# A change to a kernel

A Trainium2 kernel in raw Bass. Each change is traced through the code before it is run; then its result is given, and at the end why.

## The inputs

From the reference program:

~~~python
kernel_name = 'mk_gnn_resnorm_d4_gnn_r8_45e1c8'
~~~

The reference program's inputs, by name, type and shape:

~~~text
x: float32 [6250, 128]
src: int32 [106250]
dst: int32 [106250]
L0_gnn_W: float32 [128, 128]
L0_gnn_att_src: float32 [4, 32]
L0_gnn_att_dst: float32 [4, 32]
L0_gnn_bias: float32 [128]
L1_gnn_W1: float32 [128, 128]
L1_gnn_b1: float32 [128]
L1_gnn_W2: float32 [128, 1]
L1_gnn_b2: float32 [1]
L1_gnn_W4: float32 [128, 128]
L1_gnn_b4: float32 [128]
L2_gnn_Wq: float32 [128, 128]
L2_gnn_Wk: float32 [128, 128]
L2_gnn_Wv: float32 [128, 128]
L2_gnn_W_gcn: float32 [128, 128]
L2_gnn_b_gcn: float32 [128]
L2_gnn_W_lin: float32 [128, 128]
L2_gnn_b_lin: float32 [128]
L3_gnn_eps: float32 []
L3_gnn_W1: float32 [128, 128]
L3_gnn_b1: float32 [128]
L3_gnn_g1: float32 [128]
L3_gnn_be1: float32 [128]
L3_gnn_W2: float32 [128, 128]
L3_gnn_b2: float32 [128]
L3_gnn_g2: float32 [128]
L3_gnn_be2: float32 [128]
~~~

## The kernel

This version passes the check below. Parts that the changes do not touch are left out, as marked.

~~~python
import numpy as np
from contextlib import ExitStack
import concourse.bass as bass
from concourse import mybir
P = 128
N = 6250
E = 106250
D = 128
H = 4
HC = D // H
NB = -(-N // P)
LAST = N - (NB - 1) * P
CB = 7
NCH = NB // CB
TILES = -(-E // P)
BT = 4
RB = 4
RT = RB * BT
ITERS = -(-TILES // RT)
IC = -(-(ITERS + 1) * RT // P)
TPAD = IC * P
FULL = E // P
REST = E - FULL * P
SLOPE = 0.2
ALPHA, BETA = 0.6, 0.4
LN_EPS = 1e-5
# ... lines 27 to 38 stand in the diff
AX = mybir.AxisListType
class Chain:
    def __init__(self, eng, sem):
        self.eng, self.sem, self.n, self.i, self.per = eng, sem, 0, None, 0
    def enter(self, i, per):
        self.i, self.per, self.start = i, per, self.n
# ... lines 45 to 47 left out
    def mark(self, ins):
        ins.then_inc(self.sem, 1)
        self.n += 1
    def wait(self):
        self.eng.wait_ge(self.sem, self.n if self.i is None else self.i * self.per + self.n)
# ... lines 53 to 59 stand in the diff
            return ctx.enter_context(nc.sbuf_tensor(name, shape, dt))
        def sem(name):
            return ctx.enter_context(nc.semaphore(name))
        X = sb("X", [P, NB, D])
        AB = sb("AB", [P, NB + 1, WAB])
        sums = sb("sums", [P, NB + 1, WS])
        selfw = sb("selfw", [P, NB, H])
        valid = sb("valid", [P, NB])
        dinv = sb("dinv", [P, NB])
        ABf = AB[:, :, :].rearrange("p b c -> p (b c)")
# ... lines 70 to 88 stand in the diff
        wB = sb("wB", [P, 2 * D])
        wX = sb("wX", [P, 2 * D + 2])
# ... lines 91 to 93 left out
        row = {k: sb(f"row_{k}", [P, D]) for k in ("bias", "b1", "w2", "b4", "blin")}
        col = {k: sb(f"col_{k}", [P, 1]) for k in
# ... lines 96 to 99 left out
        relv = sb("relv", [P, IC, P])
# ... lines 101 to 114 left out
        bank = [ctx.enter_context(nc.psum_tensor(f"bank{i}", [P, 512], F32)) for i in range(8)]
# ... lines 116 to 125 left out
        def chunk(t, c, of=slice(None)):
            return t[:, bass.ds(c * CB, CB), of]
        def table_rows(l, c):
            return table[l].rearrange("(b p) c -> p b c", p=P)[:, bass.ds(c * CB, CB), :]
        def first_blocks(eng, tile, count):
            return nc.values_load_multi_w_load_instructions(
                blk[0:1, bass.ds(tile, count)], engines=[eng.engine], min_val=0, max_val=NB - 1,
                skip_runtime_bounds_check_because="every dst is below N")[1]
# ... lines 134 to 136 left out
            eng.sem_inc(S("gate" + str(eng.engine)[-4:]), 1)
        def normalise(dve, seq, nb, S, k, mask, to=lambda j: res[:, j, :]):
# ... lines 139 to 157 left out
        NORM = 3 * CB + 1
        def prepare():
            def S(name):
                return sem("prep", name)
# ... lines 162 to 180 left out
            with nc.Block() as block:
                @block.sync
                def _(sp):
                    sp.wait_ge(S("filled"), 1)
                    t0 = (IC - 1) * P
                    for v, name in ((dst_t, "dst"), (src_t, "src")):
                        e = a[name]
                        sp.dma_start(v[:, 0:IC - 1, :], e[0:t0 * P].rearrange("(c p e) -> p c e", p=P, e=P)).then_inc(S("idx"), 16)
# ... lines 189 to 201 stand in the diff
                    seq.mark(pool.memset(dst_t[:, IC - 1, :], FAR))
                    seq.mark(pool.memset(src_t[:, IC - 1, :], 0))
                    seq.mark(pool.memset(blk[:, :], 0))
                    seq.link(pool.memset(X[:, NB - 1, :], 0.0))
                    pool.sem_inc(S("filled"), 1)
                    seq.mark(pool.memset(ident[:, :], 0.0))
                    seq.mark(pool.memset(hmask[:, :], 1.0))
# ... lines 209 to 214 stand in the diff
                                                base=0, pattern=[[-1, P]], channel_multiplier=1))
                    seq.mark(pool.affine_select(out=valid[:, NB - 1:NB], in_=valid[:, NB - 1:NB], compare_op=ALU.is_ge,
                                                fill=0.0, base=LAST - 1, pattern=[[0, 1]], channel_multiplier=-1))
                    seq.link(pool.affine_select(out=hmask[:, :], in_=hmask[:, :], compare_op=ALU.is_ge, fill=0.0,
                                                base=0, pattern=[[-HC, H]], channel_multiplier=1))
                    seq.link(pool.affine_select(out=hmask[:, :], in_=hmask[:, :], compare_op=ALU.is_ge, fill=0.0,
                                                base=HC - 1, pattern=[[HC, H]], channel_multiplier=-1))
# ... lines 222 to 228 stand in the diff
                        act.dma_start(to, of).then_inc(S("w"), 16)
                    act.wait_ge(S("w"), 16 * len(loads))
                    act.sem_inc(S("weights"), 1)
                    act.wait_ge(S("wt"), 1)
                    act.activation(W["t"][:, :], bank[4][:, 0:P], ACT.Copy).then_inc(S("wt_sb"), 1)
                    act.activation(W["qT"][:, :], bank[4][:, P:2 * P], ACT.Copy).then_inc(S("wt_sb"), 1)
                    act.activation(W["kT"][:, :], bank[4][:, 2 * P:3 * P], ACT.Copy).then_inc(S("wt_sb"), 1)
# ... lines 236 to 261 left out
                def _(dve):
# ... lines 263 to 267 left out
                    seq.link(dve.tensor_copy(firstf[:, :], firsti[:, :]))
                    seq.mark(dve.tensor_copy(src_f, src_t))
# ... lines 270 to 275 stand in the diff
                    dve.wait_ge(S("weights"), 1)
                    seq.mark(dve.tensor_scalar(att[:, 0:H], hmask[:, :], col["as"][:, :], None, op0=ALU.mult))
                    seq.mark(dve.tensor_scalar(att[:, H:2 * H], hmask[:, :], col["ad"][:, :], None, op0=ALU.mult))
                    seq.link(dve.tensor_scalar(W["gram"][:, :], ones[:, :], col["bg"][:, :], None, op0=ALU.mult))
                    dve.sem_inc(S("att"), 1)
                    for j in range(2 * IC):
                        dve.wait_ge(S("turned"), min(4 * (j // 4) + 4, 2 * IC))
# ... lines 283 to 287 left out
        def project():
            def S(name):
                return sem("proj", name)
            with nc.Block() as block:
                @block.tensor
                def _(pe):
                    pe.sem_inc(S("turned"), 1)
# ... lines 295 to 321 left out
                def _(dve):
# ... lines 323 to 330 left out
                    a_s, a_d = AB[:, 0:NB, D:D + H], AB[:, 0:NB, D + H:D + 2 * H]
# ... lines 332 to 345 left out
                    seq.link(dve.tensor_tensor(own[:, :, :], own[:, :, :], AB[:, 0:NB, D + 2 * H:D + 3 * H], ALU.subtract))
                    dve.sem_inc(S("selfz"), 1)
                @block.sync
# ... lines 349 to 357 stand in the diff
                    in_offset=bass.IndirectOffsetOnAxis(ap=index, axis=0)).then_inc(S(f"landed{q}"), 16)
            for q in range(RB):
                for k in range(BT):
                    gather(q, k, srcI[:, q * BT + k:q * BT + k + 1])
# ... lines 362 to 374 stand in the diff
            act.activation(idx[:, q * BT:(q + 1) * BT], srcI[:, bass.ds(i * RT + (q + RB) * BT, BT)],
                           ACT.Copy).then_inc(S("staged"), 1)
        def mark_nodes(dve, S, tile, k):
            dve.tensor_scalar(onehot[:, k, :], iota[:, :], relF[:, bass.ds(tile, 1)], None,
                              op0=ALU.is_equal).then_inc(S("hot"), 1)
        def add_sums(dve, S, tile, k, block, width):
            dve.wait_ge(S("summed"), tile + 1)
            dve.wait_ge(S("added"), tile + 2)
            to = sums[:, bass.ds(block, 2), 0:width]
            dve.tensor_tensor(to, to, bank[4 + k % 2][:, 0:2 * width].rearrange("p (b c) -> p b c", b=2),
                              ALU.add).then_inc(S("added"), 1)
        def sum_tile(pe, S, tile, k, value, width):
            pe.wait_ge(S("added"), tile + 1)
            for b in range(2):
# ... lines 389 to 486 stand in the diff
            with nc.Block() as block:
                @block.vector
# ... lines 489 to 495 stand in the diff
                        seq.link(dve.tensor_tensor(for_heads, chunk(AB, c, slice(0, D)).rearrange("p b (h c) -> p b h c", h=H),
# ... lines 497 to 502 stand in the diff
                        seq.link(dve.scalar_tensor_tensor(tmp[:, :, :], tmp[:, :, :], 0.0, chunk(X, c), op0=ALU.max, op1=ALU.add))
                        dve.wait_ge(S("turned"), c * CB + 1)
                        dve.wait_ge(S("kept"), c + 1)
                        normalise(dve, seq, CB, S, c + 1, valid[:, bass.ds(c * CB, CB)])
                        dve.sem_inc(S("res"), 1)
                        seq.leave(NCH)
# ... lines 509 to 522 stand in the diff
                    with pe.Fori(0, NCH) as c:
                        pe.wait_ge(S("res"), c + 1)
                        pe.transpose(bank[0][:, 0:P], res[:, 0, :], ident[:, :]).then_inc(S("turned"), 1)
                        for j in range(CB):
                            if j + 1 < CB:
                                t = pe.transpose(bank[(j + 1) % 2][:, 0:P], res[:, j + 1, :], ident[:, :])
                                t.then_inc(S("turned"), 1)
# ... lines 530 to 534 left out
                def _(act):
                    act.sem_inc(S("ab"), 2)
                    with act.Fori(0, NCH) as c:
# ... lines 538 to 542 left out
                        for j in range(CB):
                            act.wait_ge(S("turned"), c * CB + j + 2)
                            act.activation(xT[:, j % 2, :], bank[j % 2][:, 0:P], ACT.Copy).then_inc(S("xT"), 1)
                            if j:
                                to_ab(j - 1)
                        to_ab(CB - 1)
                @block.sync
# ... lines 550 to 558 stand in the diff
                return sem("e1", name)
# ... lines 560 to 651 stand in the diff
            with nc.Block() as block:
# ... lines 653 to 660 stand in the diff
                        seq.enter(c, 5 + NORM + 1)
                        def per_node(t):
                            return t.unsqueeze(2).broadcast_to([P, CB, D]) if len(t.shape) == 2 else t.broadcast_to([P, CB, D])
                        r4 = chunk(AB, c, slice(D, 2 * D))
                        seq.link(dve.scalar_tensor_tensor(tmp[:, :, :], chunk(sums, c, slice(D, D + 1)).broadcast_to([P, CB, D]), 1.0, chunk(X, c),
# ... lines 666 to 672 stand in the diff
                        dve.wait_ge(S("kept"), c + 1)
                        normalise(dve, seq, CB, S, c + 1, valid[:, bass.ds(c * CB, CB)])
                        dve.sem_inc(S("res"), 1)
                        seq.link(dve.tensor_tensor(r4, res[:, :, :], dinv[:, bass.ds(c * CB, CB)].unsqueeze(2).broadcast_to([P, CB, D]), ALU.mult))
                        dve.sem_inc(S("scaled"), 1)
                        seq.leave(NCH)
                @block.gpsimd
                def _(pool):
                    pool.sem_inc(S("kept"), 1)
                    with pool.Fori(0, NCH) as c:
                        pool.wait_ge(S("sums_used"), c + 1)
                        pool.tensor_copy(chunk(sums, c), zeros(CB, WS)).then_inc(S("cleared"), 1)
                        pool.wait_ge(S("res"), c + 1)
                        pool.tensor_copy(chunk(X, c), res[:, :, :]).then_inc(S("kept"), 1)
                    pool.wait_ge(S("kept"), NCH + 1)
                    pool.wait_ge(S("cleared"), NCH)
# ... lines 689 to 704 left out
                def _(act):
                    act.wait_ge(S("deg"), 1)
                    act.activation(dinv[:, :], dinv[:, :], ACT.Sqrt, bias=ones[:, 0:1]).then_inc(S("rootdeg"), 1)
                    with act.Fori(0, NCH) as c:
                        roots(act, CB, S, c + 1)
                @block.sync
                def _(sp):
                    with sp.Fori(0, NCH) as c:
                        sp.wait_ge(S("scaled"), c + 1)
                        sp.dma_start(table_rows(2, c), chunk(AB, c, slice(D, 2 * D))).then_inc(S("stored"), 16)
                    sp.wait_ge(S("stored"), 16 * NCH)
        def plain_edge_loops(S, l, before_pe, before_act, before_dve):
# ... lines 717 to 723 stand in the diff
                    with pe.Fori(0, ITERS) as i:
                        for q in range(RB):
                            t0, m = i * RT + q * BT, (q % 2) * BT
                            pe.wait_ge(S(f"landed{q}"), (i + 1) * 16 * BT)
                            for k in range(BT):
                                pe.wait_ge(S("hot"), t0 + k + 1)
                                sum_tile(pe, S, t0 + k, m + k, rows[:, q * BT + k, 0:D], D)
                @block.scalar
                def _(act):
                    before_act(act)
                    with act.Fori(0, ITERS) as i:
                        for q in range(RB):
                            act.wait_ge(S(f"landed{q}"), (i + 1) * 16 * BT)
                            stage_indices(act, S, i, q)
                @block.vector
                def _(dve):
                    before_dve(dve)
                    dve.sem_inc(S("added"), 2)
# ... lines 742 to 750 stand in the diff
        def edges2():
            def S(name):
                return sem("e2", name)
# ... lines 754 to 768 left out
                pe.sem_inc(S("turned"), 1)
# ... lines 770 to 833 left out
            def S(name):
                return sem("n2", name)
# ... lines 836 to 864 left out
                        pool.tensor_copy(chunk(sums, c), zeros(CB, WS)).then_inc(S("cleared"), 1)
# ... lines 866 to 871 left out
                    pe.sem_inc(S("turned"), 1)
# ... lines 873 to 882 left out
                def _(act):
                    with act.Fori(0, NCH) as c:
                        for j in range(CB):
                            act.wait_ge(S("turned"), c * CB + j + 2)
                            act.activation(xT[:, j % 2, :], bank[j % 2][:, 0:P], ACT.Copy).then_inc(S("xT"), 1)
                        roots(act, CB, S, c + 1)
                @block.sync
                def _(sp):
                    with sp.Fori(0, NCH) as c:
                        sp.wait_ge(S("kept"), c + 2)
                        sp.dma_start(table_rows(3, c), chunk(X, c)).then_inc(S("stored"), 16)
                    sp.wait_ge(S("stored"), 16 * NCH)
# ... lines 895 to 898 left out
        def nodes3():
            def S(name):
                return sem("n3", name)
# ... lines 902 to 907 left out
            with nc.Block() as block:
# ... lines 909 to 946 left out
                    pe.sem_inc(S("turned"), 1)
# ... lines 948 to 974 left out
                def _(pool):
                    pool.sem_inc(S("done"), 2)
                @block.scalar
                def _(act):
# ... lines 979 to 985 left out
                    def product(layer):
                        def step(m, width, b):
                            act.wait_ge(S("p" + layer), m + 1)
                            act.activation(HT[1][:, bass.ds(m * FM, width)], bank[2 + b][:, 0:width], ACT.Identity,
                                           bias=col["lb" + layer][:, :]).then_inc(S("y" + layer), 1)
# ... lines 991 to 995 left out
                    def relu1(m, width, b):
                        act.activation(HT[0][:, bass.ds(m * FM, width)], HT[1][:, bass.ds(m * FM, width)], ACT.Relu,
                                       bias=bnmv[:, 5:6], scale=bnmv[:, 4:5]).then_inc(S("relu1"), 1)
# ... lines 999 to 1001 left out
                    def relu2(m, width, b):
                        act.wait_ge(S("back"), m + 1)
                        act.activation(relu[b].rearrange("p k f -> p (k f)")[:, 0:width], HT[1][:, bass.ds(m * FM, width)], ACT.Relu,
                                       bias=bnmv[:, 5:6], scale=bnmv[:, 4:5]).then_inc(S("relu2"), 1)
# ... lines 1006 to 1008 left out
                def _(sp):
                    with sp.Fori(0, NFM) as m:
                        sp.wait_ge(S("done"), m + 3)
                        sp.dma_start(out[0:NFM * FM].rearrange("(b p) c -> p b c", p=P)[:, bass.ds(m * 4, 4), :],
                                     X[:, bass.ds(m * 4, 4), :]).then_inc(S("wrote"), 16)
                    sp.wait_ge(S("done"), NFM + 3)
                    sp.dma_start(out[NFM * FM:N], X[0:FREST, NB - 1, :]).then_inc(S("wrote"), 16)
                    sp.wait_ge(S("wrote"), 16 * (NFM + 1))
# ... lines 1017 to 1031 left out
def kernel(**inputs):
# ... lines 1033 to 1035 left out
    arrays, args = {}, {}
    for name in INPUTS:
        v = np.ascontiguousarray(inputs[name])
        v = v.reshape(v.shape or (1,))
# ... lines 1040 to 1045 stand in the diff
~~~

## The check

Each version is built for the chip and then run in the instruction-level simulator with its race detector on. The run must end, and the outputs must be finite and agree with the reference within bounds. A version can fail by a data race, a semaphore race, a deadlock, NaN or inf, wrong values, a read of memory that it has not written, or a refusal by the build. The simulator fills memory that was never written with NaN and refuses most reads of bytes that still belong to an earlier tile.

## Change 1, to the kernel above

~~~diff
--- before.py
+++ after.py
@@ -27,12 +27,13 @@
 BN_EPS = 1e-5
 RANGE = 60.0
 FAR = 30000
-WS = D + H
+WS = D + H + 1
 WAB = 2 * D
 FM = 512
 NFM = N // FM
 FREST = N - NFM * FM
 F32 = mybir.dt.float32
+BF16 = mybir.dt.bfloat16
 I32 = mybir.dt.int32
 ALU = mybir.AluOpType
 ACT = mybir.ActivationFunctionType
@@ -53,7 +54,7 @@
     def link(self, ins):
         self.mark(ins)
         self.wait()
-def gnn(nc, a, out, table):
+def gnn(nc, a, out, table, rel):
     ctx = ExitStack()
     with ctx:
         def sb(name, shape, dt=F32):
@@ -70,19 +71,24 @@
         HT = [ABf[:, 0:NB * P], ABf[:, NB * P:2 * NB * P]]
         srcI = sb("srcI", [P, TPAD], I32)
         relF = sb("relF", [P, TPAD])
-        blk = sb("blk", [1, TPAD], I32)
+        blk = sb("blk", [1, BT + TPAD], I32)
+        relB = sb("relB", [P, RB, BT * P], BF16)
         idx = sb("idx", [P, RT], I32)
         onehot = sb("onehot", [P, 2 * BT, 2 * P])
-        onehotT = sb("onehotT", [P, BT, 2, P])
-        rows = sb("rows", [P, RT, 2 * D])
+        onehotT = sb("onehotT", [P, 2, 2, BT * P])
+        dist = sb("dist", [P, 2, 2 * P])
+        rows = sb("rows", [P, RT, 2 * D + 1])
         msg = sb("msg", [P, 2 * BT, WS])
         diff = sb("diff", [P, 2, BT, D])
-        prod = sb("prod", [P, D])
+        minus = sb("minus", [P, BT])
         score = sb("score", [P, 2, BT, H])
         logit = sb("logit", [P, 2, BT])
         ident = sb("ident", [P, P])
         ones = sb("ones", [P, P])
         iota = sb("iota", [P, 2 * P])
+        node = sb("node", [P, 2])
+        degree = sb("degree", [P, NB])
+        relb = sb("relb", [P, IC, P], BF16)
         hmask = sb("hmask", [P, H])
         eps_ln = sb("eps_ln", [P, 1])
         wA = sb("wA", [P, D + 2 * H])
@@ -189,13 +195,15 @@
                         sp.dma_start(v[0:FULL - t0, IC - 1, :], e[t0 * P:FULL * P].rearrange("(p e) -> p e", e=P)).then_inc(S("idx"), 16)
                         sp.dma_start(v[FULL - t0:FULL - t0 + 1, IC - 1, 0:REST],
                                      e[FULL * P:E].rearrange("(p e) -> p e", p=1)).then_inc(S("idx"), 16)
-                    sp.dma_start(blk[0:1, 0:FULL], a["dst"][0:FULL * P].rearrange("(t e) -> e t", e=P)[0:1, :],
+                    sp.dma_start(blk[0:1, BT:BT + FULL], a["dst"][0:FULL * P].rearrange("(t e) -> e t", e=P)[0:1, :],
                                  allow_slow_non_contiguous=True).then_inc(S("first"), 16)
-                    sp.dma_start(blk[0:1, FULL:FULL + 1],
+                    sp.dma_start(blk[0:1, BT + FULL:BT + FULL + 1],
                                  a["dst"][FULL * P:FULL * P + 1].rearrange("(p e) -> p e", p=1)).then_inc(S("first"), 16)
                     sp.dma_start(X[:, 0:NB - 1, :], a["x"][0:(NB - 1) * P].rearrange("(b p) c -> p b c", p=P)).then_inc(S("x"), 16)
                     sp.dma_start(X[0:LAST, NB - 1, :], a["x"][(NB - 1) * P:N]).then_inc(S("x"), 16)
-                    sp.wait_ge(S("x"), 32)
+                    sp.wait_ge(S("relb"), 1)
+                    sp.dma_start(rel.rearrange("(c p e) -> p c e", p=P, e=P), relb[:, :, :]).then_inc(S("x"), 16)
+                    sp.wait_ge(S("x"), 48)
                 @block.gpsimd
                 def _(pool):
                     seq = Chain(pool, S("pool"))
@@ -209,6 +217,8 @@
                     seq.mark(pool.memset(valid[:, :], 1.0))
                     seq.mark(pool.memset(ones[:, :], 1.0))
                     seq.mark(pool.memset(eps_ln[:, :], LN_EPS))
+                    seq.mark(pool.iota(node[:, :], pattern=[[P, 2]], base=0, channel_multiplier=1,
+                                       allow_small_or_imprecise_dtypes=True))
                     seq.link(pool.iota(iota[:, :], pattern=[[1, 2 * P]], base=0, channel_multiplier=0,
                                        allow_small_or_imprecise_dtypes=True))
                     seq.mark(pool.affine_select(out=ident[:, :], in_=ident[:, :], compare_op=ALU.not_equal, fill=1.0,
@@ -222,7 +232,8 @@
                     pool.sem_inc(S("consts"), 1)
                     seq.mark(pool.memset(sums[:, :, :], 0.0))
                     seq.mark(pool.memset(AB[:, NB, :], 0.0))
-                    seq.link(pool.memset(msg[:, :, D:D + H], 1.0))
+                    seq.mark(pool.memset(rows[:, :, 2 * D:2 * D + 1], 1.0))
+                    seq.link(pool.memset(msg[:, :, WS - 1:WS], 1.0))
                 @block.scalar
                 def _(act):
                     for to, of in loads:
@@ -270,6 +281,7 @@
                     seq.link(dve.tensor_tensor(relv[:, :, :], dst_t, firstf[:, :].unsqueeze(2).broadcast_to([P, IC, P]),
                                                ALU.subtract))
                     dve.sem_inc(S("tof"), 1)
+                    dve.tensor_copy(relb[:, :, :], relv[:, :, :]).then_inc(S("relb"), 1)
                     dve.wait_ge(S("first"), 32)
                     seq.mark(dve.tensor_scalar(blk[:, :], blk[:, :], 7, None, op0=ALU.logical_shift_right))
                     dve.wait_ge(S("consts"), 1)
@@ -349,9 +361,9 @@
                 def _(sp):
                     with sp.Fori(0, NCH) as c:
                         sp.wait_ge(S("out_free"), 2 + (c + 1) * CB)
-                        sp.dma_start(table_rows(0, c), chunk(AB, c, slice(0, WS))).then_inc(S("stored"), 16)
+                        sp.dma_start(table_rows(0, c), chunk(AB, c, slice(0, D + H))).then_inc(S("stored"), 16)
                     sp.wait_ge(S("stored"), 16 * NCH)
-        def gather_all(pool, l, S, width, taken, extra):
+        def gather_all(pool, l, S, width, taken, before, extra):
             def gather(q, k, index):
                 pool.indirect_dma_start(
                     out=rows[:, q * BT + k, 0:width], out_offset=None, in_=table[l],
@@ -362,13 +374,13 @@
             with pool.Fori(1, ITERS) as i:
                 for q in range(RB):
                     pool.wait_ge(S("staged"), i * RB + q - (RB - 1))
-                    pool.wait_ge(taken, i * RT + q * BT - (RT - BT))
+                    pool.wait_ge(taken, i * RT + q * BT - (RT - BT) + before)
                     pass_gate(pool, S)
                     for k in range(BT):
                         gather(q, k, idx[:, q * BT + k:q * BT + k + 1])
             if extra:
                 pool.wait_ge(S("staged"), ITERS * RB - (RB - 1))
-                pool.wait_ge(taken, ITERS * RT - (RT - BT))
+                pool.wait_ge(taken, ITERS * RT - (RT - BT) + before)
                 for k in range(BT):
                     gather(0, k, idx[:, k:k + 1])
         def stage_indices(act, S, i, q):
@@ -389,98 +401,132 @@
                 m = pe.matmul(bank[4 + k % 2][:, b * width:(b + 1) * width], onehot[:, k, b * P:(b + 1) * P],
                               value, start=True, stop=True)
             m.then_inc(S("summed"), 1)
-        def turn(pe, k):
-            pe.transpose(bank[k % 2][:, 0:P], onehot[:, k, 0:P], ident[:, :])
-            return pe.transpose(bank[k % 2][:, P:2 * P], onehot[:, k, P:2 * P], ident[:, :])
-        def take_turned(act, k):
-            return act.activation(onehotT[:, k % BT, :, :],
-                                  bank[k % 2][:, 0:2 * P].rearrange("p (b e) -> p b e", b=2), ACT.Copy)
+        def load_rel(sp, S):
+            def load(s, q):
+                sp.dma_start(relB[:, q, :], rel[bass.ds(s * BT * P, BT * P)].partition_broadcast(P)).then_inc(S(f"rel{q}"), 16)
+            for q in range(RB):
+                load(q, q)
+            with sp.Fori(1, ITERS) as i:
+                for q in range(RB):
+                    sp.wait_ge(S("hotT"), i * RB + q - (RB - 1))
+                    load(i * RB + q, q)
+            for q in range(2):
+                sp.wait_ge(S("hotT"), ITERS * RB + q - (RB - 1))
+                load(ITERS * RB + q, q)
+        def mark_edges(dve, S, s, q, rounds):
+            dve.wait_ge(S(f"rel{q}"), rounds * 16)
+            if not isinstance(s, int) or s > 1:
+                dve.wait_ge(S("spread"), (s - 1) * BT)
+            for b in range(2):
+                t = dve.tensor_scalar(onehotT[:, q % 2, b, :], relB[:, q, :], node[:, b:b + 1], None, op0=ALU.is_equal)
+            t.then_inc(S("hotT"), 1)
+        def spread(pe, S, s, q, blocks, columns, width):
+            pe.wait_ge(S("hotT"), s + 1)
+            for k in range(BT):
+                for b in range(2):
+                    t = pe.matmul(bank[q % 2][:, k * width:(k + 1) * width], onehotT[:, q % 2, b, k * P:(k + 1) * P],
+                                  AB[:, bass.ds(blocks[k] + b, 1), columns].rearrange("p o c -> p (o c)"),
+                                  start=(b == 0), stop=(b == 1))
+                t.then_inc(S("spread"), 1)
+        def distance(act, S, t0, k):
+            act.wait_ge(S("hot"), t0 + k + 1)
+            act.activation(dist[:, k % 2, :], iota[:, :], ACT.Abs, scale=-1.0,
+                           bias=relF[:, bass.ds(t0 + k, 1)]).then_inc(S("dist"), 1)
+        def sum_in_bank(pe, S, k, hot, value, width):
+            for b in range(2):
+                m = pe.matmul(bank[4 + k][:, b * width:(b + 1) * width], hot[b], value, start=True, stop=True)
+            m.then_inc(S("summed"), 1)
+        def sum_zeros(pe, S, width):
+            for k in range(BT):
+                sum_in_bank(pe, S, k, [ident[:, :]] * 2, iota[:, 0:1].broadcast_to([P, width]), width)
+        def add_tile(dve, S, after, k, block, width):
+            dve.wait_ge(S("summed"), after + 1)
+            dve.wait_ge(S("added"), after + 1)
+            to = sums[:, bass.ds(block, 2), 0:width]
+            dve.tensor_tensor(to, to, bank[4 + k][:, 0:2 * width].rearrange("p (b c) -> p b c", b=2),
+                              ALU.add).then_inc(S("added"), 1)
         def edges0():
             def S(name):
                 return sem("e0", name)
+            spread_columns = slice(D + H, D + 3 * H)
             with nc.Block() as block:
                 @block.gpsimd
                 def _(pool):
-                    gather_all(pool, 0, S, WS, S("msgs"), False)
+                    gather_all(pool, 0, S, D + H, S("msgs"), 0, True)
+                @block.sync
+                def _(sp):
+                    load_rel(sp, S)
                 @block.tensor
                 def _(pe):
-                    def spread(m, k, blks):
-                        for b in range(2):
-                            t = pe.matmul(bank[2 + m][:, k * 2 * H:(k + 1) * 2 * H], onehotT[:, k, b, :],
-                                          AB[:, bass.ds(blks[k] + b, 1), D + H:D + 3 * H].rearrange("p o c -> p (o c)"),
-                                          start=(b == 0), stop=(b == 1))
-                        t.then_inc(S("spread"), 1)
-                    blks = first_blocks(pe, 0, BT)
-                    for k in range(BT):
-                        pe.wait_ge(S("hot"), k + 1)
-                        if k >= 2:
-                            pe.wait_ge(S("hotT"), k - 1)
-                        turn(pe, k).then_inc(S("turned"), 1)
-                    for k in range(BT):
-                        pe.wait_ge(S("hotT"), k + 1)
-                        spread(0, k, blks)
+                    sum_zeros(pe, S, WS)
+                    blks = first_blocks(pe, BT, 2 * BT)
+                    for q in range(2):
+                        spread(pe, S, q, q, blks[q * BT:(q + 1) * BT], spread_columns, 2 * H)
                     with pe.Fori(0, ITERS) as i:
+                        first = first_blocks(pe, i * RT + 3 * BT, RT)
                         for q in range(RB):
                             t0, m = i * RT + q * BT, (q % 2) * BT
-                            blks = first_blocks(pe, t0 + BT, BT)
+                            pe.wait_ge(S("scored"), i * RB + q + 1)
+                            spread(pe, S, i * RB + q + 2, q, first[q * BT:(q + 1) * BT], spread_columns, 2 * H)
                             for k in range(BT):
-                                pe.wait_ge(S("hot"), t0 + BT + k + 1)
-                                pe.wait_ge(S("hotT"), t0 + BT + k - 1)
-                                turn(pe, (BT - m) + k).then_inc(S("turned"), 1)
-                                if k >= 1:
-                                    pe.wait_ge(S("hotT"), t0 + BT + k)
-                                    spread(1 - q % 2, k - 1, blks)
-                            pe.wait_ge(S("hotT"), t0 + 2 * BT)
-                            spread(1 - q % 2, BT - 1, blks)
-                            for k in range(BT):
+                                pe.wait_ge(S("hot"), t0 + k + 3)
                                 pe.wait_ge(S("msgs"), t0 + k + 1)
-                                sum_tile(pe, S, t0 + k, m + k, msg[:, m + k, :], WS)
+                                pe.wait_ge(S("added"), t0 + k + 2)
+                                sum_in_bank(pe, S, k, [onehot[:, m + k, b * P:(b + 1) * P] for b in range(2)], msg[:, m + k, :], WS)
                 @block.scalar
                 def _(act):
-                    for k in range(BT):
-                        act.wait_ge(S("turned"), k + 1)
-                        take_turned(act, k).then_inc(S("hotT"), 1)
+                    def weights_and_onehot(s, q):
+                        m = (q % 2) * BT
+                        act.wait_ge(S("scored"), s + 1)
+                        if not isinstance(s, int):
+                            act.wait_ge(S("summed"), s * BT)
+                        act.activation(msg[:, m:m + BT, D:D + H], score[:, q % 2, :, :], ACT.Exp).then_inc(S("weighed"), 1)
+                        distance(act, S, s * BT, 0)
+                        for k in range(BT):
+                            if k + 1 < BT:
+                                distance(act, S, s * BT, k + 1)
+                            act.wait_ge(S("dist"), s * BT + k + 1)
+                            act.activation(onehot[:, m + k, :], dist[:, k % 2, :], ACT.Relu, scale=-1.0,
+                                           bias=ones[:, 0:1]).then_inc(S("hot"), 1)
+                    act.sem_inc(S("hot"), 2)
+                    weights_and_onehot(0, 0)
                     with act.Fori(0, ITERS) as i:
                         for q in range(RB):
-                            m = (q % 2) * BT
-                            act.wait_ge(S("scored"), i * RB + q + 1)
-                            act.activation(msg[:, m:m + BT, D:D + H], score[:, q % 2, :, :], ACT.Exp).then_inc(S("weighed"), 1)
+                            weights_and_onehot(i * RB + q + 1, (q + 1) % RB)
                             stage_indices(act, S, i, q)
-                            for k in range(BT):
-                                tile = i * RT + (q + 1) * BT + k
-                                act.wait_ge(S("turned"), tile + 1)
-                                act.wait_ge(S("spread"), tile - BT + 1)
-                                take_turned(act, k).then_inc(S("hotT"), 1)
                 @block.vector
                 def _(dve):
-                    dve.sem_inc(S("added"), 2)
+                    dve.sem_inc(S("added"), 1)
                     seq = Chain(dve, S("dve"))
-                    for k in range(BT):
-                        mark_nodes(dve, S, k, k)
+                    def scores(s, q, rounds):
+                        sc, a_s = score[:, q % 2, :, :], rows[:, q * BT:(q + 1) * BT, D:D + H]
+                        of_dst = bank[q % 2][:, 0:BT * 2 * H].rearrange("p (k c) -> p k c", k=BT)
+                        dve.wait_ge(S("spread"), s * BT + BT)
+                        dve.wait_ge(S(f"landed{q}"), rounds * 16 * BT)
+                        seq.link(dve.tensor_tensor(sc, a_s, of_dst[:, :, 0:H], ALU.add))
+                        seq.link(dve.scalar_tensor_tensor(sc, sc, SLOPE, sc, op0=ALU.mult, op1=ALU.max))
+                        dve.tensor_tensor(sc, sc, of_dst[:, :, H:2 * H], ALU.subtract).then_inc(S("scored"), 1)
+                    mark_edges(dve, S, 0, 0, 1)
+                    mark_edges(dve, S, 1, 1, 1)
+                    scores(0, 0, 1)
                     with dve.Fori(0, ITERS) as i:
                         seq.enter(i, 2 * RB)
+                        first = first_blocks(dve, i * RT, RT)
                         for q in range(RB):
                             t0, m = i * RT + q * BT, (q % 2) * BT
-                            blks = first_blocks(dve, t0, BT)
-                            got = rows[:, q * BT:(q + 1) * BT, :]
-                            sc = score[:, q % 2, :, :]
-                            of_dst = bank[2 + q % 2][:, 0:BT * 2 * H].rearrange("p (k c) -> p k c", k=BT)
-                            dve.wait_ge(S("spread"), t0 + BT)
-                            dve.wait_ge(S(f"landed{q}"), (i + 1) * 16 * BT)
-                            seq.link(dve.tensor_tensor(sc, got[:, :, D:D + H], of_dst[:, :, 0:H], ALU.add))
-                            seq.link(dve.scalar_tensor_tensor(sc, sc, SLOPE, sc, op0=ALU.mult, op1=ALU.max))
-                            dve.tensor_tensor(sc, sc, of_dst[:, :, H:2 * H], ALU.subtract).then_inc(S("scored"), 1)
-                            for k in range(BT):
-                                mark_nodes(dve, S, t0 + BT + k, (BT - m) + k)
+                            mark_edges(dve, S, i * RB + q + 2, (q + 2) % RB, i + (1 if q + 2 < RB else 2))
+                            scores(i * RB + q + 1, (q + 1) % RB, i + (1 if q + 1 < RB else 2))
                             dve.wait_ge(S("weighed"), i * RB + q + 1)
                             for k in range(BT):
                                 w = msg[:, m + k, D:D + H].unsqueeze(2).broadcast_to([P, H, HC])
                                 dve.tensor_tensor(msg[:, m + k, 0:D].rearrange("p (h c) -> p h c", h=H),
-                                                  got[:, k, 0:D].rearrange("p (h c) -> p h c", h=H), w,
+                                                  rows[:, q * BT + k, 0:D].rearrange("p (h c) -> p h c", h=H), w,
                                                   ALU.mult).then_inc(S("msgs"), 1)
-                            for k in range(BT):
-                                add_sums(dve, S, t0 + k, m + k, blks[k], WS)
+                                add_tile(dve, S, t0 + k, k, first[q * BT + k], WS)
                         seq.leave(ITERS)
+                    blks = first_blocks(dve, ITERS * RT, BT)
+                    for k in range(BT):
+                        add_tile(dve, S, ITERS * RT + k, k, blks[k], WS)
         def nodes0():
             def S(name):
                 return sem("n0", name)
@@ -489,7 +535,7 @@
                 def _(dve):
                     seq = Chain(dve, S("dve"))
                     with dve.Fori(0, NCH) as c:
-                        seq.enter(c, 7 + NORM)
+                        seq.enter(c, 8 + NORM)
                         acc, w0 = chunk(sums, c, slice(0, D)), chunk(selfw, c)
                         seq.mark(dve.tensor_tensor(den, chunk(sums, c, slice(D, D + H)), w0, ALU.add))
                         for_heads = tmp[:, :, :].rearrange("p b (h c) -> p b h c", h=H)
@@ -497,6 +543,7 @@
                                                    w0.unsqueeze(3).broadcast_to([P, CB, H, HC]), ALU.mult))
                         seq.mark(dve.reciprocal(den, den))
                         seq.link(dve.tensor_tensor(tmp[:, :, :], tmp[:, :, :], acc, ALU.add))
+                        seq.link(dve.tensor_copy(degree[:, bass.ds(c * CB, CB)].unsqueeze(2), chunk(sums, c, slice(WS - 1, WS))))
                         dve.sem_inc(S("sums_used"), 1)
                         seq.link(dve.tensor_tensor(for_heads, for_heads, den.unsqueeze(3).broadcast_to([P, CB, H, HC]), ALU.mult))
                         seq.link(dve.tensor_tensor(tmp[:, :, :], tmp[:, :, :], row["bias"][:, :].unsqueeze(1).broadcast_to([P, CB, D]), ALU.add))
@@ -509,14 +556,13 @@
                 @block.gpsimd
                 def _(pool):
                     pool.sem_inc(S("kept"), 1)
-                    pool.memset(msg[:, :, D + 1:D + 2], 1.0).then_inc(S("cleared"), 1)
                     with pool.Fori(0, NCH) as c:
                         pool.wait_ge(S("sums_used"), c + 1)
                         pool.tensor_copy(chunk(sums, c), zeros(CB, WS)).then_inc(S("cleared"), 1)
                         pool.wait_ge(S("res"), c + 1)
                         pool.tensor_copy(chunk(X, c), res[:, :, :]).then_inc(S("kept"), 1)
                     pool.wait_ge(S("kept"), NCH + 1)
-                    pool.wait_ge(S("cleared"), NCH + 1)
+                    pool.wait_ge(S("cleared"), NCH)
                 @block.tensor
                 def _(pe):
                     pe.sem_inc(S("turned"), 1)
@@ -550,9 +596,9 @@
                 def _(sp):
                     with sp.Fori(0, NCH) as c:
                         sp.wait_ge(S("kept"), c + 2)
-                        sp.dma_start(table_rows(1, c)[:, :, 0:D], chunk(X, c)).then_inc(S("stored"), 16)
+                        sp.dma_start(table_rows(1, c)[:, :, D:2 * D], chunk(X, c)).then_inc(S("stored"), 16)
                         sp.wait_ge(S("ab"), 2 + (c + 1) * CB)
-                        sp.dma_start(table_rows(1, c)[:, :, D:2 * D], chunk(AB, c, slice(0, D))).then_inc(S("stored"), 16)
+                        sp.dma_start(table_rows(1, c)[:, :, 0:D], chunk(AB, c, slice(0, D))).then_inc(S("stored"), 16)
                     sp.wait_ge(S("stored"), 2 * 16 * NCH)
         def edges1():
             def S(name):
@@ -560,92 +606,88 @@
             with nc.Block() as block:
                 @block.gpsimd
                 def _(pool):
-                    gather_all(pool, 1, S, 2 * D, S("msgs"), True)
+                    gather_all(pool, 1, S, 2 * D, S("summed"), BT, True)
+                @block.sync
+                def _(sp):
+                    load_rel(sp, S)
                 @block.tensor
                 def _(pe):
-                    def spread(m, k, block):
-                        for b in range(2):
-                            t = pe.matmul(bank[2 + m][:, k * D:(k + 1) * D], onehotT[:, k, b, :],
-                                          AB[:, bass.ds(block + b, 1), 0:D].rearrange("p o c -> p (o c)"),
-                                          start=(b == 0), stop=(b == 1))
-                        t.then_inc(S("spread"), 1)
-                    blks = first_blocks(pe, 0, BT)
-                    for k in range(BT):
-                        pe.wait_ge(S("hot"), k + 1)
-                        if k >= 2:
-                            pe.wait_ge(S("hotT"), k - 1)
-                        turn(pe, k).then_inc(S("turned"), 1)
+                    sum_zeros(pe, S, D + 1)
+                    blks = first_blocks(pe, BT, 2 * BT)
                     pe.wait_ge(S("b1"), 1)
-                    for k in range(BT):
-                        pe.wait_ge(S("hotT"), k + 1)
-                        spread(0, k, blks[k])
-                        pe.wait_ge(S("hot"), BT + k + 1)
-                        pe.wait_ge(S("hotT"), BT + k - 1)
-                        turn(pe, BT + k).then_inc(S("turned"), 1)
+                    for q in range(2):
+                        spread(pe, S, q, q, blks[q * BT:(q + 1) * BT], slice(0, D), D)
                     with pe.Fori(0, ITERS) as i:
+                        first = first_blocks(pe, i * RT + 3 * BT, RT)
                         for q in range(RB):
                             t0, m = i * RT + q * BT, (q % 2) * BT
-                            blks = first_blocks(pe, t0 + BT, BT)
+                            pe.wait_ge(S("scored"), t0 + BT)
+                            spread(pe, S, i * RB + q + 2, q, first[q * BT:(q + 1) * BT], slice(0, D), D)
                             for k in range(BT):
-                                pe.wait_ge(S("hotT"), t0 + BT + k + 1)
-                                spread(1 - q % 2, k, blks[k])
-                            for k in range(BT):
-                                pe.wait_ge(S("msgs"), t0 + k + 1)
-                                sum_tile(pe, S, t0 + k, m + k, msg[:, m + k, 0:D + 2], D + 2)
-                                pe.wait_ge(S("hot"), t0 + 2 * BT + k + 1)
-                                pe.wait_ge(S("hotT"), t0 + 2 * BT + k - 1)
-                                turn(pe, m + k).then_inc(S("turned"), 1)
+                                pe.wait_ge(S("hot"), t0 + k + 3)
+                                pe.wait_ge(S("added"), t0 + k + 2)
+                                sum_in_bank(pe, S, k, [onehot[:, m + k, b * P:(b + 1) * P] for b in range(2)],
+                                            rows[:, q * BT + k, D:2 * D + 1], D + 1)
                 @block.scalar
                 def _(act):
-                    for k in range(2 * BT):
-                        act.wait_ge(S("turned"), k + 1)
-                        if k >= BT:
-                            act.wait_ge(S("spread"), k - BT + 1)
-                        take_turned(act, k).then_inc(S("hotT"), 1)
+                    def gates_and_onehot(s, q):
+                        m = (q % 2) * BT
+                        gate = score[:, q % 2, :, 0]
+                        distance(act, S, s * BT, 0)
+                        act.wait_ge(S("scored"), s * BT + BT)
+                        act.activation(gate, logit[:, q % 2, :], ACT.Sigmoid, bias=col["b2"][:, :]).then_inc(S("gated"), 1)
+                        distance(act, S, s * BT, 1)
+                        act.wait_ge(S("gated"), 2 * s + 3)
+                        act.activation(minus[:, :], gate, ACT.Copy, scale=-1.0).then_inc(S("gated"), 1)
+                        act.wait_ge(S("gated"), 2 * s + 4)
+                        if not isinstance(s, int):
+                            act.wait_ge(S("summed"), s * BT)
+                        for k in range(BT):
+                            if k >= 1 and k + 1 < BT:
+                                distance(act, S, s * BT, k + 1)
+                            act.wait_ge(S("dist"), s * BT + k + 1)
+                            act.activation(onehot[:, m + k, :], dist[:, k % 2, :], ACT.Relu, scale=minus[:, k:k + 1],
+                                           bias=gate[:, k:k + 1]).then_inc(S("hot"), 1)
+                    act.sem_inc(S("hot"), 2)
+                    act.sem_inc(S("gated"), 2)
+                    gates_and_onehot(0, 0)
                     with act.Fori(0, ITERS) as i:
                         for q in range(RB):
-                            m = (q % 2) * BT
-                            act.wait_ge(S("scored"), i * RT + (q + 1) * BT)
-                            act.activation(msg[:, m:m + BT, D:D + 1], logit[:, q % 2, :].unsqueeze(2), ACT.Sigmoid,
-                                           bias=col["b2"][:, :]).then_inc(S("gated"), 1)
-                            act.wait_ge(S("gated"), i * RB + q + 1)
-                            for k in range(BT):
-                                act.activation(msg[:, m + k, 0:D], rows[:, q * BT + k, 0:D], ACT.Copy,
-                                               scale=msg[:, m + k, D:D + 1]).then_inc(S("msgs"), 1)
-                                tile = i * RT + (q + 2) * BT + k
-                                act.wait_ge(S("turned"), tile + 1)
-                                act.wait_ge(S("spread"), tile - BT + 1)
-                                take_turned(act, k).then_inc(S("hotT"), 1)
+                            gates_and_onehot(i * RB + q + 1, (q + 1) % RB)
                             stage_indices(act, S, i, q)
                 @block.vector
                 def _(dve):
-                    def logits(q, m, tiles, rounds):
-                        dve.wait_ge(S("spread"), tiles)
+                    dve.sem_inc(S("added"), 1)
+                    seq = Chain(dve, S("dve"))
+                    def logits(s, q, rounds):
+                        m = q % 2
+                        dve.wait_ge(S("spread"), s * BT + BT)
                         dve.wait_ge(S(f"landed{q}"), rounds * 16 * BT)
-                        seq.link(dve.tensor_tensor(diff[:, m, :, :], bank[2 + m][:, :].rearrange("p (k c) -> p k c", k=BT),
-                                                   rows[:, q * BT:(q + 1) * BT, D:2 * D], ALU.subtract))
+                        seq.link(dve.tensor_tensor(diff[:, m, :, :], bank[m][:, :].rearrange("p (k c) -> p k c", k=BT),
+                                                   rows[:, q * BT:(q + 1) * BT, 0:D], ALU.subtract))
+                        if not isinstance(s, int):
+                            dve.wait_ge(S("gated"), 2 * s - 1)
                         for k in range(BT):
                             dve.scalar_tensor_tensor(diff[:, m, k, :], diff[:, m, k, :], 0.0, row["w2"][:, :], op0=ALU.max,
                                                      op1=ALU.mult, accum_out=logit[:, m, k:k + 1]).then_inc(S("scored"), 1)
-                    dve.sem_inc(S("added"), 2)
-                    seq = Chain(dve, S("dve"))
-                    for k in range(BT):
-                        mark_nodes(dve, S, k, k)
                     dve.tensor_tensor(AB[:, 0:NB, 0:D], AB[:, 0:NB, 0:D], row["b1"][:, :].unsqueeze(1).broadcast_to([P, NB, D]),
                                       ALU.add).then_inc(S("b1"), 1)
-                    for k in range(BT):
-                        mark_nodes(dve, S, BT + k, BT + k)
-                    logits(0, 0, BT, 1)
+                    mark_edges(dve, S, 0, 0, 1)
+                    mark_edges(dve, S, 1, 1, 1)
+                    logits(0, 0, 1)
                     with dve.Fori(0, ITERS) as i:
                         seq.enter(i, RB)
+                        first = first_blocks(dve, i * RT, RT)
                         for q in range(RB):
-                            t0, m = i * RT + q * BT, (q % 2) * BT
-                            blks = first_blocks(dve, t0, BT)
-                            logits((q + 1) % RB, 1 - q % 2, t0 + 2 * BT, i + (1 if q + 1 < RB else 2))
+                            t0 = i * RT + q * BT
+                            mark_edges(dve, S, i * RB + q + 2, (q + 2) % RB, i + (1 if q + 2 < RB else 2))
+                            logits(i * RB + q + 1, (q + 1) % RB, i + (1 if q + 1 < RB else 2))
                             for k in range(BT):
-                                add_sums(dve, S, t0 + k, m + k, blks[k], D + 2)
-                                mark_nodes(dve, S, t0 + 2 * BT + k, m + k)
+                                add_tile(dve, S, t0 + k, k, first[q * BT + k], D + 1)
                         seq.leave(ITERS)
+                    blks = first_blocks(dve, ITERS * RT, BT)
+                    for k in range(BT):
+                        add_tile(dve, S, ITERS * RT + k, k, blks[k], D + 1)
         def nodes1():
             def S(name):
                 return sem("n1", name)
@@ -653,8 +695,7 @@
                 @block.vector
                 def _(dve):
                     seq = Chain(dve, S("dve"))
-                    gates, degree = sums[:, 0:NB, D], sums[:, 0:NB, D + 1]
-                    dve.tensor_copy(dinv[:, :], degree).then_inc(S("deg"), 1)
+                    dve.tensor_copy(dinv[:, :], degree[:, :]).then_inc(S("deg"), 1)
                     dve.wait_ge(S("rootdeg"), 1)
                     seq.link(dve.reciprocal(dinv[:, :], dinv[:, :]))
                     with dve.Fori(0, NCH) as c:
@@ -666,7 +707,7 @@
                                                           op0=ALU.add, op1=ALU.mult))
                         seq.mark(dve.tensor_tensor(tmp[:, :, :], tmp[:, :, :], chunk(sums, c, slice(0, D)), ALU.subtract))
                         seq.link(dve.tensor_tensor(r4, r4, row["b4"][:, :].unsqueeze(1).broadcast_to([P, CB, D]), ALU.add))
-                        seq.link(dve.tensor_tensor(r4, r4, chunk(sums, c, slice(D + 1, D + 2)).broadcast_to([P, CB, D]), ALU.mult))
+                        seq.link(dve.tensor_tensor(r4, r4, degree[:, bass.ds(c * CB, CB)].unsqueeze(2).broadcast_to([P, CB, D]), ALU.mult))
                         dve.sem_inc(S("sums_used"), 1)
                         seq.link(dve.tensor_tensor(tmp[:, :, :], tmp[:, :, :], r4, ALU.add))
                         dve.wait_ge(S("gram_free"), c + 1)
@@ -717,7 +758,7 @@
             with nc.Block() as block:
                 @block.gpsimd
                 def _(pool):
-                    gather_all(pool, l, S, D, S("summed"), False)
+                    gather_all(pool, l, S, D, S("summed"), 0, False)
                 @block.tensor
                 def _(pe):
                     before_pe(pe)
@@ -742,9 +783,10 @@
                     for k in range(BT):
                         mark_nodes(dve, S, k, k)
                     with dve.Fori(0, ITERS) as i:
+                        first = first_blocks(dve, BT + i * RT, RT)
                         for q in range(RB):
                             t0, m = i * RT + q * BT, (q % 2) * BT
-                            blks = first_blocks(dve, t0, BT)
+                            blks = first[q * BT:(q + 1) * BT]
                             for k in range(BT):
                                 mark_nodes(dve, S, t0 + BT + k, (BT - m) + k)
                                 add_sums(dve, S, t0 + k, m + k, blks[k], D)
@@ -1040,6 +1082,7 @@
         arrays["in_" + name] = v
         args[name] = nc.dram_tensor("in_" + name, v.shape, mybir.dt.from_np(v.dtype), kind="ExternalInput").ap()
     out = nc.dram_tensor("out_x", (N, D), F32, kind="ExternalOutput").ap()
-    tables = [nc.dram_tensor(f"table{l}", (NB * P, w), F32).ap() for l, w in enumerate((WS, 2 * D, D, D))]
-    gnn(nc, args, out, tables)
+    tables = [nc.dram_tensor(f"table{l}", (NB * P, w), F32).ap() for l, w in enumerate((D + H, 2 * D, D, D))]
+    rel = nc.dram_tensor("rel", (TPAD * P,), BF16).ap()
+    gnn(nc, args, out, tables, rel)
     return run_bass_kernel_spmd(nc, [arrays], core_ids=[0]).results[0]["out_x"]
~~~

### Trace

1. The diff, hunk by hunk.
 - Constants: `WS` 132 to 133; `BF16` is new.
 - Buffers: `blk` gains BT leading columns. `relB`, `dist`, `minus`, `node`, `degree` and `relb` are new. `onehotT` becomes [P,2,2,512]; `rows` is 257 wide; `prod` goes.
 - prepare: `blk` DMAs shift by 4; `relb` is copied and stored to DRAM `rel`; `x` is waited to 48; `node` iota; ones in `rows[..2D]` and `msg[..WS-1]`.
 - project and table 0: width D+H.
 - `gather_all`: new `before`.
 - Helpers: `load_rel`, `mark_edges`, `spread`, `distance`, `sum_in_bank`, `sum_zeros`, `add_tile`.
 - edges0 and edges1: spread in banks 0/1, sums in banks 4..7, adds one step late.
 - nodes0: a `degree` copy, one fewer `cleared`. nodes1 reads `degree`. Table 1 halves swap. plain loops read `BT + i*RT`.

2. Constants: NB=49, TILES=831, RT=16, ITERS=52, IC=7, TPAD=896. Steps s=4i+q run 0..207, with look-ahead to 209.

3. `rel`. `relb` is copied after the `seq.link` on `relv`; SP waits `relb` 1, stores, then waits `x` 48, all inside prepare. The `first` DMAs precede the `relb` wait, and the copy precedes `dve.wait_ge(S("first"), 32)`, so there is no cycle. The layout `(c p e)` puts tile t at rel[128t]. Is bf16 exact? A valid offset lies in 0..255, which bf16 holds; FAR-derived values come through the same `relv` as `relF`. The highest load, s=209, ends at 107520 of 114688.

4. `relB` reuse. `load(s)` waits hotT ≥ s-3, which is the mark of s-4 in the same slot. `mark_edges` rounds are s//4+1: at q=2, s=4i+4 uses slot 0 with i+2. Slots 0 and 1 receive 53 loads, and marks 208 and 209 wait for them. Each `rel{q}` has one DMA in flight, since hotT follows the preceding wait, so another DMA's partial increments cannot meet it.

5. `onehotT`. A mark of s>1 waits spread ≥ 4(s-1), so steps to s-2 have been read. Only the second tensor_scalar carries `then_inc(S("hotT"), 1)`. Can PE see half 0 unfinished? The Trainium skill calls VectorE's queue strict FIFO and says the next op does not start until the pipe empties, though a next op that is not held starts earlier. It also warns that this drain is not a visibility fence for a directly following reader. Here a whole further 512-column instruction stands between, and the wait is on that instruction's completion. No failure follows from the code, but this is a place of residual doubt.

6. Spread banks. PE's s+2 writes bank s%2 after scored ≥ s+1 (edges0) or ≥ 4s+4 (edges1), so the last DVE read of that bank is finished. Step 0 writes bank 0 for s=2 after scores(0); DVE meanwhile reads bank 1. Widths are 32 and 512 columns, within one bank. Each k opens and closes its group before the next `start`, so clearing the bank's bits harms nothing.

7. Delayed sums. `sum_zeros` uses ident and iota column 0, which is 0, and gives sum indices 0..3. Tile t is sum index t+4. PE's tile t waits added ≥ t+2: the initial 1 plus adds 0..t, which frees bank 4+k. `add_tile(n)` waits summed ≥ n+1 and added ≥ n+1, which serialises the read-modify-write. The block index is blk[n], tile n-4 after the shift; blk[0..3] is the memset zero. The tail adds 832..835 cover tiles 828..831. 2*133=266 columns fit a bank.

8. edges0, first trip. The prologue marks 0 and 1, PE spreads both, scores(0) gives scored 1, and ACT gives weighed 1 and hot 2+4=6. PE spreads 2 once DVE marks 2 (spread ≥ 4, from the prologue). DVE scores 1 and multiplies; PE tile 0 waits hot 3, msgs 1, added 2; add 0 uses the zero sum. Does ACT's weights(s+1), waiting summed ≥ 4(s+1), close a cycle? That asks sums through step s-1, whose inputs come from ACT step s-2 and DVE step s-1; no cycle.

9. edges0, a middle trip and the last. weights(s) overwrites msg and onehot slots used at s-2; summed ≥ 4s equals four zeros plus tiles through s-2. DVE's msg writes inherit that through weighed s+1. scores(s+1) overwrites score of s-1 after weighed ≥ s in the previous step. At s=207 scores(208) wants landed0 at 53*64: one first gather, 51 in the loop, one extra (`True`). Gather reuse waits msgs ≥ 4s-12, which is step s-4. `idx` slot q is rewritten after scored ≥ s+2, which implies landing of step s. PE's `first` reaches blk[843] of 900.

10. `dist`. Hot starts at 2, so `distance` of tile t waits for tile t-2's Relu, the last reader of that half; the Relu waits on `dist`. The result max(0, 1-|rel-iota|) is 1 or 0 for integers. Bias and scale as [P,1] pointers are what the skill gives ACTIVATE.

11. edges1 values. Relu(gate - gate·|d|) gives gate at d=0 and zero elsewhere. Multiplying `rows[.., D:2*D+1]` sums gate·x and gate, matching nodes1's columns 0:D and D. Table 1 now holds AB in 0:D and X in D:2D, matching `logits` and the sum. The ones column is written in prepare, and gathers write at most 0:2D.

12. edges1 order. `gated` starts at 2; sigmoid(s) gives 2s+3, minus gives 2s+4, and both are waited before use. Is `minus`, held once, overwritten under the preceding step's Relus? `distance(act, S, s * BT, 1)` waits hot ≥ 4s+2, so tiles to 4s-1 are complete; that closes it. `logit` reuse waits gated ≥ 2s-1, sigmoid(s-2). Rows reuse waits summed ≥ 4s-12+4, the sums of s-4. PE has no `landed` wait, yet hot leads back through ACT and scored to DVE's `landed`. `b1` is the first DVE operation and PE waits for it before spreading.

13. Chain counts. edges0 has two links per step, 2*RB. edges1 has one, RB. nodes0 gains one link, and 7 becomes 8. `degree` reads column 132 before `sums_used`; the memset behind the extra `cleared` is gone and its wait drops to NCH. All 49 columns are filled before nodes1.

14. Plain loops. `BT + i*RT` reads tiles 16i..16i+15, right for the shift; `before` 0 keeps the old waits.

15. Space. Growth is about 12 KiB. The printed buffers come to about 175 KB of the roughly 208 KiB usable, but several allocations are left out, so the total cannot be formed. Whether an unprinted line still names `prod` or depends on the old `WS` is also not visible.

16. Weighing. No printed line fails. The riskiest new access is PE's read of both `onehotT` halves on one hotT increment; DVE's in-order issue and the wait on the later instruction's completion close it. The single `minus` buffer is closed by `distance` at k=1. The remaining doubt is the unseen space and registers. The forecast is a pass.

Verdict before the run: it passes the check (chance of passing: 77 in 100).

### Result

The version passed the check.

## Why change 1 passed

A near version failed with a data race:

~~~text
RaceCondition: Single-core race (core 0)
WRITE(logit) without proper synchronization with prior op READ(logit) which is Activation instruction #2288, but this WRITE is only synchronized with Activation instructions through #2286.
Prior Instruction I-3245 : ACT Activation wait:S[e1_scored]>=4 out=[dt.float32@score_set:[[32, 128], [4, 4]]] in=[dt.float32@logit_set:[[8, 128], [1, 4]], dt.float32@col_b2_set:[[1, 128], [1, 1]], 1, 0] func=ActivationFunctionType.Sigmoid  update:S[e1_gated]++1
[cut]
~~~

From that version to this one:

~~~diff
--- before.py
+++ after.py
@@ -638,7 +638,7 @@
                         act.activation(gate, logit[:, q % 2, :], ACT.Sigmoid, bias=col["b2"][:, :]).then_inc(S("gated"), 1)
                         distance(act, S, s * BT, 1)
-                        act.wait_ge(S("gated"), 2 * s + 1)
+                        act.wait_ge(S("gated"), 2 * s + 3)
                         act.activation(minus[:, :], gate, ACT.Copy, scale=-1.0).then_inc(S("gated"), 1)
-                        act.wait_ge(S("gated"), 2 * s + 2)
+                        act.wait_ge(S("gated"), 2 * s + 4)
                         if not isinstance(s, int):
                             act.wait_ge(S("summed"), s * BT)
@@ -650,4 +650,5 @@
                                            bias=gate[:, k:k + 1]).then_inc(S("hot"), 1)
                     act.sem_inc(S("hot"), 2)
+                    act.sem_inc(S("gated"), 2)
                     gates_and_onehot(0, 0)
                     with act.Fori(0, ITERS) as i:
@@ -665,4 +666,6 @@
                         seq.link(dve.tensor_tensor(diff[:, m, :, :], bank[m][:, :].rearrange("p (k c) -> p k c", k=BT),
                                                    rows[:, q * BT:(q + 1) * BT, 0:D], ALU.subtract))
+                        if not isinstance(s, int):
+                            dve.wait_ge(S("gated"), 2 * s - 1)
                         for k in range(BT):
                             dve.scalar_tensor_tensor(diff[:, m, k, :], diff[:, m, k, :], 0.0, row["w2"][:, :], op0=ALU.max,
~~~

In `edges1`, `logit` has two halves. Step s writes half s%2 through `accum_out=logit[:, m, k:k + 1]`, and ACT's Sigmoid of step s-2 is the last reader of that half.

Without the gated wait, DVE's other printed waits do not cover that reader. `logits(2)` needs spread 12, which PE produces after scored 4, hotT and `b1`. The `add_tile` calls of step 0 use the zero sums 0..3. None of these needs Sigmoid 0.

The near version lacked the wait. Its message names the Sigmoid waiting `S[e1_scored]>=4`, which is step 0, as the unsynchronised READ of `logit`. The cut message does not print the WRITE's instruction, so `logits(2)` is the likely one.

The passing version adds `dve.wait_ge(S("gated"), 2 * s - 1)`. With `act.sem_inc(S("gated"), 2)`, Sigmoid s brings gated to 2s+3, so Sigmoid s-2 brings it to 2s-1. At s=2 the wait is 3, met by 2 plus Sigmoid 0. At s=1 it is 1, met by the initial 2. ACT's own waits move by the same 2, to `2 * s + 3` and `2 * s + 4`.

The rule comes from the message, the counts from the code: a write must be ordered after the other engine's earlier read.

The trace in hindsight. The forecast was right. Step 12 decided it, with "`logit` reuse waits gated ≥ 2s-1, sigmoid(s-2)"; the recount agrees. Step 16 ranked `onehotT` and `minus` above `logit`, the access whose missing wait failed in the near run. Step 15 rested on left-out allocations: the pass settles that the build found space. Step 5's doubt, PE reading both halves on one `hotT` increment, is settled for the checker only; on the chip it is not run.

To carry over. When one engine refills a two-slot buffer that another engine reads, find the wait that proves the read two steps back is complete, and count it at the first reuse. When an initial increment shifts that semaphore, recount every wait on it.
